# A change to a kernel

A Trainium2 kernel in Tile for eight cores. Each change is traced through the code before it is run; then its result is given, and at the end why.

## The inputs

From the reference program:

~~~python
kernel_name = 'mk_xattn_ffn_d1_seqx_r8_f7040b'
~~~

The reference program's inputs, by name, type and shape, before any split over the cores:

~~~text
x: bfloat16 [16, 128, 256]
ctx_2048: bfloat16 [16, 128, 256]
L0_xattn_Wq: bfloat16 [512, 256]
L0_xattn_Wk: bfloat16 [256, 64]
L0_xattn_Wv: bfloat16 [256, 64]
L0_xattn_Wsk: bfloat16 [256, 64]
L0_xattn_Wsv: bfloat16 [256, 64]
L0_xattn_Wo: bfloat16 [256, 256]
L0_ffn_w1: bfloat16 [1024, 256]
L0_ffn_w2: bfloat16 [256, 1024]
~~~

## The kernel

This version passes the check below.

~~~python
import ml_dtypes
import numpy as np
import concourse.bass as bass
import concourse.tile as tile
from concourse import mybir
from concourse.libnrt import CoreAddress, get_dma_mask_from_physical, logical_to_physical_core_id
ACT = mybir.ActivationFunctionType
ALU = mybir.AluOpType
ENG = mybir.EngineType
BF = mybir.dt.bfloat16
F16 = mybir.dt.float16
F32 = mybir.dt.float32
AX = mybir.AxisListType
EPS = 1e-5
MAGIC = 1536.0
NEG = -1.0e30
MASKED = -3.0e4
RSQ8 = 1.0 / np.sqrt(8.0)
Q_CLIP, K_CLIP, SHIFT = 6.0, 2.375, 31.0
DEN_MIN, DEN_MAX = 1e-30, 1e34
ALL = [list(range(8))]
def input_shard_spec():
    eight = ("core_a", "core_b", "hbm")
    return {
        "x": (eight, None, None),
        "ctx_2048": (eight, None, None),
        "L0_ffn_w1": (eight, None),
        "L0_ffn_w2": (None, eight),
    }
def _bias_table():
    kk = np.arange(32)[:, None]
    qq = np.arange(32)[None, :]
    def lane(delta, window):
        ok = (delta >= 0) & (delta < window)
        return delta, ok
    main = [lane(32 + qq - kk, 64), lane(32 + qq - kk, 32), lane(qq - kk, 64), lane(qq - kk, 32)]
    extra = [lane(qq - kk, 64), lane(qq - kk, 32), lane(64 + qq - kk, 64), lane(64 + qq - kk, 64)]
    out = np.zeros((4, 32, 8, 3, 4, 32), np.float32)
    for h in range(32):
        slope = 2.0 ** (-8.0 * h / 32)
        for t, lanes in enumerate((main, main, extra)):
            for l, (delta, ok) in enumerate(lanes):
                out[(l + 2 * (h // 4)) % 4, :, h // 4, t, h % 4] = np.where(ok, -slope * delta - SHIFT, MASKED)
    return out.reshape(128, 3072).astype(np.float16)
def _distance_table():
    key, query = np.arange(128)[None, :], np.arange(128)[:, None]
    delta = query - key
    parts = [np.where((delta >= 0) & (delta < w), -delta, NEG) for w in (64, 32)]
    return np.concatenate(parts, axis=1).astype(np.float32)
def kernel(tc, ins, outs):
    nc = tc.nc
    out = outs[0]
    x, ctxt = ins["x"], ins["ctx_2048"]
    bias_d = nc.inline_tensor(_bias_table(), name="bias_tab")
    ident_d = nc.inline_tensor(np.eye(128, dtype=np.float32).astype(ml_dtypes.bfloat16), name="ident_tab")
    gm = np.zeros((128, 4), np.float32)
    for p in range(128):
        gm[p, (p % 32) // 8] = 1.0
    gmask_d = nc.inline_tensor(gm.astype(ml_dtypes.bfloat16), name="gmask_tab")
    dist_d = nc.inline_tensor(_distance_table(), name="dist_tab")
    with (
        tc.sbuf_pool(name="const", bufs=1) as cp,
        tc.sbuf_pool(name="work", bufs=2) as wp,
        tc.sbuf_pool(name="pexp", bufs=8) as pp,
        tc.psum_pool(name="psum", bufs=1) as ps_pool,
    ):
        def bank(shape, dtype, name, b):
            return ps_pool.tile(shape, dtype, name=name, offset=2048 * b)
        xs = cp.tile([128, 2, 256], BF, name="xs")
        cs = cp.tile([128, 2, 256], BF, name="cs")
        wq = cp.tile([128, 4, 256], BF, name="wq")
        wk = cp.tile([128, 2, 2, 64], BF, name="wk")
        wv = cp.tile([128, 2, 2, 64], BF, name="wv")
        wo = cp.tile([128, 2, 256], BF, name="wo")
        woc = cp.tile([128, 2, 257], BF, name="woc")
        ws = cp.tile([128, 2, 256], BF, name="ws")
        bt = cp.tile([128, 8, 3, 128], F16, name="bt")
        idb = cp.tile([128, 128], BF, name="idb")
        idh = cp.tile([128, 128], F16, name="idh")
        gmask = cp.tile([128, 4], BF, name="gmask")
        gmask32 = cp.tile([128, 4], F32, name="gmask32")
        qc = [cp.tile([128, 2, 128], BF, name=f"qc{b}") for b in range(2)]
        kraw = [cp.tile([128, 2, 4, 2, 32], BF, name=f"kraw{b}") for b in range(2)]
        ind = cp.tile([128, 25, 128], BF, name="ind")
        onesb = cp.tile([128, 1], BF, name="onesb")
        dn = cp.tile([128, 4, 16], F32, name="dn")
        flag = cp.tile([128, 1], F32, name="flag")
        flags = cp.tile([128, 8, 1], F32, name="flags")
        unsafe = cp.tile([128, 1], mybir.dt.int32, name="unsafe")
        mhalf = cp.tile([128, 4], F32, name="mhalf")
        ones = cp.tile([128, 128], F32, name="ones")
        warm = cp.tile([128, 512], BF, name="warm")
        dummy = cp.tile([128, 1], F32, name="dummy")
        wkx = cp.tile([128, 2, 2, 8, 4, 8], BF, name="wkx")
        vt = [cp.tile([128, 6, 8, 32], BF, name=f"vt{b}") for b in range(2)]
        actp = cp.tile([128, 2, 4, 4, 2, 32], BF, name="actp")
        kt = [cp.tile([128, 2, 4, 2, 32], BF, name=f"kt{b}") for b in range(2)]
        qb = [cp.tile([128, 2, 4, 128], BF, name=f"qb{b}") for b in range(2)]
        pv = [None, None]
        ss = cp.tile([128, 2], F32, name="ss")
        rs = cp.tile([128, 8, 2], F32, name="rs")
        wt_mine = cp.tile([128, 4, 128], BF, name="wt_mine")
        wt = cp.tile([128, 8, 4, 128], BF, name="wt")
        mine = [cp.tile([128, 256], BF, name=f"mine{b}") for b in range(2)]
        ev = [cp.tile([128, 8, 256], BF, name=f"ev{b}") for b in range(2)]
        irms = cp.tile([128, 2], F32, name="irms")
        rms = cp.tile([128, 2], F32, name="rms")
        V, S, G, T = nc.vector, nc.scalar, nc.gpsimd, nc.tensor
        with (
            tc.manual_schedule(engines={ENG.PE, ENG.Activation, ENG.DVE, ENG.Pool, ENG.SP}),
            tc.collective(
                replica_groups=ALL, shared_outs=[rs[:], wt[:], flags[:], ev[0][:], ev[1][:]], sems=8
            ) as cc,
        ):
            sem_ss, sem_wt, sem_fl = cc.sems[:3]
            btv = bias_d[:, :].rearrange("p (h t c) -> p h t c", h=8, t=3)
            nc.sync.dma_start(out=xs[:], in_=x.rearrange("b t d -> t b d"))
            S.dma_start(out=cs[:], in_=ctxt.rearrange("b t d -> t b d"))
            nc.sync.dma_start(out=idb[:], in_=ident_d[:, :])
            S.dma_start(out=wk[:, 0], in_=ins["L0_xattn_Wsk"].rearrange("(k p) c -> p k c", p=128))
            nc.sync.dma_start(out=wk[:, 1], in_=ins["L0_xattn_Wk"].rearrange("(k p) c -> p k c", p=128))
            nc.sync.dma_start(out=wq[:], in_=ins["L0_xattn_Wq"].rearrange("(k p) c -> p k c", p=128))
            nc.sync.dma_start(out=gmask[:], in_=gmask_d[:, :])
            nc.sync.dma_start(out=bt[:, 0:2], in_=btv[:, 0:2])
            nc.sync.dma_start(out=ws[:, 0], in_=ins["L0_ffn_w1"][:, :])
            nc.sync.dma_start(
                out=ws[:, 1].rearrange("p (k f) -> p k f", k=2),
                in_=ins["L0_ffn_w2"].rearrange("(k p) f -> p k f", p=128),
            )
            nc.sync.dma_start(out=bt[:, 2:4], in_=btv[:, 2:4])
            nc.sync.dma_start(out=wv[:, 0], in_=ins["L0_xattn_Wsv"].rearrange("(k p) c -> p k c", p=128))
            nc.sync.dma_start(out=wv[:, 1], in_=ins["L0_xattn_Wv"].rearrange("(k p) c -> p k c", p=128))
            nc.sync.dma_start(out=bt[:, 4:8], in_=btv[:, 4:8])
            nc.sync.dma_start(out=wo[:], in_=ins["L0_xattn_Wo"].rearrange("(k p) c -> p k c", p=128))
            V.memset(warm[:].bitcast(F32), 0.0)
            V.memset(dummy[:], 0.0)
            for b in range(2):
                V.memset(vt[b][:].rearrange("p t h d -> p (t h d)").bitcast(F32), 0.0)
            S.activation(out=dummy[:], in_=dummy[:], func=ACT.Exp)
            G.memset(mhalf[:, 0:2], -0.5)
            G.memset(mhalf[:, 2:4], 0.5)
            G.memset(ones[:], 1.0)
            G.memset(onesb[:], 1.0)
            blocks = (1, 2, 3, 0, 2, 3)
            cols = [16 * (i % 2) for i in blocks]
            def init_v(b):
                for ty, lo, n in ((0, 0, 4), (1, 0, 4), (2, 0, 4), (3, 0, 2), (4, 3, 1), (5, 2, 1)):
                    for l in range(lo, lo + n) if n < 4 else (None,):
                        r = slice(0, 128) if l is None else slice(32 * l, 32 * l + 32)
                        G.memset(vt[b][r, ty, :, cols[ty] + 8 : cols[ty] + 9], 1.0)
            for src in range(2):
                G.memset(actp[:, src, :, :, 1 - src], 0.0)
            init_v(0)
            def expand_k(s, eng):
                eng(
                    out=wkx[:, s].rearrange("p k h g d -> p (k h) g d"),
                    in_=wk[:, s].rearrange("p k (h d) -> p (k h) d", d=8).unsqueeze(2).broadcast_to([128, 16, 4, 8]),
                )
            S.copy(out=idh[:], in_=idb[:])
            expand_k(0, S.copy)
            def wake(n, bk):
                t = bank([128, 512], F32, f"wake{wake.n}", bk)
                wake.n += 1
                for _ in range(n):
                    T.matmul(t[:], warm[:, 0:128], warm[:], start=True, stop=True, skip_group_check=True)
            wake.n = 0
            wake(6, 2)
            mvs, rstd, xn, xc, xh = [], [], [], [], []
            for b in range(2):
                st = wp.tile([128, V.BN_STATS_DIM], F32, name=f"st{b}")
                mv = cp.tile([128, 3], F32, name=f"mv{b}")
                V.bn_stats(out=st[:], in_=xs[:, b])
                V.bn_aggr(out=mv[:, 0:2], in_=st[:])
                V.tensor_scalar(out=mv[:, 2:3], in0=mv[:, 1:2], scalar1=EPS, scalar2=None, op0=ALU.add)
                r = cp.tile([128, 1], F32, name=f"rstd{b}")
                G.tensor_tensor(out=r[:], in0=mv[:, 2:3], in1=mhalf[:, 0:1], op=ALU.pow)
                mvs.append(mv)
                rstd.append(r)
                xn.append(cp.tile([128, 256], BF, name=f"xn{b}"))
                xc.append(cp.tile([128, 257], F32, name=f"xc{b}"))
                xh.append(cp.tile([128, 2, 257], BF, name=f"xh{b}"))
                if b == 0:
                    expand_k(1, G.tensor_copy)
            G.tensor_copy(out=gmask32[:], in_=gmask[:])
            init_v(1)
            tpc = bank([128, 4, 128], BF, "tpc", 4)
            for b in range(2):
                for c in range(2):
                    T.transpose(tpc[:, 2 * b + c], cs[:, b, c * 128 : c * 128 + 128], idb[:])
            S.copy(out=actp[:, 0, :, :, 0], in_=tpc[:].rearrange("p n (c t) -> p n c t", c=4))
            wake(1, 2)
            def norm(b):
                V.tensor_scalar(
                    out=xn[b][:], in0=xs[:, b], scalar1=mvs[b][:, 0:1], scalar2=rstd[b][:, 0:1], op0=ALU.subtract, op1=ALU.mult
                )
            turned = {}
            def norm_turn_a(b):
                turned[b] = bank([128, 2, 128], BF, f"tpx{b}", (2, 5)[b])
                for c in range(2):
                    T.transpose(turned[b][:, c], xn[b][:, c * 128 : c * 128 + 128], idb[:])
            def norm_turn_b(b, eng):
                eng(out=actp[:, 1, 2 * b : 2 * b + 2, :, 1], in_=turned[b][:].rearrange("p k (c t) -> p k c t", c=4))
            def act(b, s, kc):
                return actp[:, s, 2 * b + kc, :, s]
            kps, qps = {}, {}
            kbanks = [bank([128, 1, 2, 128], F32, "kp00", 0), None]
            qbanks = [bank([128, 1, 128], F32, "qp00", 1), None]
            kbanks[1] = bank([128, 3, 128], F32, "kq01", 4)
            kps[0, 0], qps[0, 0] = kbanks[0][:, 0], qbanks[0][:, 0:1]
            kps[0, 1], qps[0, 1] = kbanks[1][:, 0:2], kbanks[1][:, 2:3]
            kp1 = bank([128, 2, 2, 128], F32, "kp1", 7)
            qp1 = bank([128, 2, 128], F32, "qp1", 6)
            for ch in range(2):
                kps[1, ch], qps[1, ch] = kp1[:, ch], qp1[:, ch : ch + 1]
            def proj_kq(b, ch, s):
                kp, qp = kps[b, ch], qps[b, ch]
                def keys():
                    for kc in range(2):
                        T.matmul(
                            kp[:, s],
                            wkx[:, s, kc, 4 * ch : 4 * ch + 4].rearrange("p h g d -> p (h g d)"),
                            act(b, s, kc),
                            start=(kc == 0), stop=(kc == 1), skip_group_check=True,
                        )
                if s == 0:
                    keys()
                for kc in range(2):
                    T.matmul(
                        qp[:, 0], wq[:, 2 * s + kc, ch * 128 : ch * 128 + 128], act(b, s, kc),
                        start=(s == 0 and kc == 0 and (b == 0 or ch == 0)), stop=(s == 1 and kc == 1),
                        skip_group_check=True,
                    )
                if s == 1:
                    keys()
            def evac_k(b, ch):
                S.activation(
                    out=kraw[b][:, ch].rearrange("p c s k -> p s c k"),
                    in_=kps[b, ch].rearrange("p s (c k) -> p s c k", k=32), func=ACT.Copy, scale=RSQ8,
                )
            def clip_k(b, ch):
                V.tensor_scalar(
                    out=kt[b][:, ch].rearrange("p c s k -> p (c s k)"), in0=kraw[b][:, ch].rearrange("p c s k -> p (c s k)"),
                    scalar1=K_CLIP, scalar2=-K_CLIP, op0=ALU.min, op1=ALU.max,
                )
            def clip_q(b, ch):
                V.tensor_scalar(
                    out=qc[b][:, ch], in0=qps[b, ch][:, 0], scalar1=Q_CLIP, scalar2=-Q_CLIP, op0=ALU.min, op1=ALU.max
                )
            def mask_q(b, ch, n=4):
                V.tensor_tensor(
                    out=qb[b][:, ch, 0:n],
                    in0=qc[b][:, ch].unsqueeze(1).broadcast_to([128, n, 128]),
                    in1=gmask[:, 0:n].unsqueeze(2).broadcast_to([128, n, 128]),
                    op=ALU.mult,
                )
                for g in range(n, 4):
                    G.tensor_scalar(
                        out=qb[b][:, ch, g], in0=qc[b][:, ch], scalar1=gmask32[:, g : g + 1], scalar2=0.0, op0=ALU.mult, op1=ALU.add
                    )
            marks = []
            def mark(o, x, c, op):
                marks.append(lambda: V.tensor_scalar(out=o, in0=x, scalar1=c, scalar2=0.0, op0=op, op1=ALU.add))
            for b in range(2):
                for lo, n, x, c in (
                    (0, 2, qc[b][:].rearrange("p c q -> p (c q)"), 0.99 * Q_CLIP),
                    (4, 4, kt[b][:].rearrange("p h c s k -> p (h c s k)"), 0.99 * K_CLIP),
                ):
                    for e, op in ((0, ALU.is_ge), (1, ALU.is_le)):
                        at = 12 * b + lo + n * e
                        mark(ind[:, at : at + n].rearrange("p c q -> p (c q)"), x, c * (1 - 2 * e), op)
            def fill():
                if marks:
                    marks.pop(0)()
            def mark_den():
                d = dn[:].rearrange("p b h -> p (b h)")
                V.tensor_scalar(out=ind[:, 24, 0:64], in0=d, scalar1=DEN_MIN, scalar2=0.0, op0=ALU.is_lt, op1=ALU.add)
                V.tensor_scalar(out=ind[:, 24, 64:128], in0=d, scalar1=DEN_MAX, scalar2=0.0, op0=ALU.is_gt, op1=ALU.add)
            counts = []
            def count(lo, hi, bk):
                if lo == 0:
                    counts.append(bank([128, 1], F32, "count", bk))
                for c in range(lo, hi):
                    T.matmul(
                        counts[0][:], ind[:, c], onesb[:], start=(c == 0), stop=(c == 24), skip_group_check=True
                    )
            def flag_set():
                V.tensor_scalar(out=flag[:], in0=counts[0][:], scalar1=0.5, scalar2=None, op0=ALU.is_ge)
            def flag_share():
                inc = cc.remote_dma_broadcast_einops(flags[:], flag[:], remote_sem=sem_fl, repeat="R p f -> S p R f")
                cc.wait_inc(sem_fl, inc, acquire=[flags[:]])
            def flag_total():
                st_flag.append(bank([128, 8], F32, "flagsum", 7))
                T.matmul(st_flag[0][:], ones[:], flags[:, :, 0], start=True, stop=True)
            st_flag = []
            def flag_read():
                V.tensor_reduce(out=unsafe[:], in_=st_flag[0][:], axis=AX.X, op=ALU.max)
            vps = {}
            def proj_v(b):
                vps[b] = vp = bank([128, 3, 64], F32, f"vp{b}", 4 + b)
                for i in range(3):
                    for s in range(2):
                        for kc in range(2):
                            T.matmul(
                                vp[:, i],
                                actp[:, s, 2 * b + kc, i : i + 2].rearrange("p c l t -> p (c l t)"),
                                wv[:, s, kc],
                                start=(s == 0 and kc == 0), stop=(s == 1 and kc == 1),
                            )
            def evac_v(b):
                vp = vps[b]
                V.tensor_copy(
                    out=vt[b][:, 0:3:2, :, 16:24], in_=vp[:, 0:3:2].rearrange("p i (h d) -> p i h d", d=8)
                )
                V.tensor_copy(out=vt[b][:, 1, :, 0:8], in_=vp[:, 1].rearrange("p (h d) -> p h d", d=8))
                for ty, l, m, n in ((3, 0, 0, 2), (4, 3, 0, 1), (5, 2, 2, 1)):
                    V.tensor_copy(
                        out=vt[b][32 * l : 32 * l + 32 * n, ty, :, cols[ty] : cols[ty] + 8],
                        in_=vp[32 * m : 32 * m + 32 * n, 0].rearrange("p (h d) -> p h d", d=8),
                    )
            pes = {}
            def scores(u):
                b, ch, jp = u // 4, (u // 2) % 2, u % 2
                ps = bank([128, 2, 512], F32, f"sc{u}", (2, 0)[u % 2])
                for jj in range(2):
                    for l in (0, 2):
                        k = 32 * ((l + 2 * jj) % 4)
                        src = bt[k : k + 64, ch * 4 + jp * 2 + jj]
                        T.matmul(
                            ps[32 * l : 32 * l + 64, jj],
                            idh[k : k + 64, k : k + 64],
                            bass.AP(src.tensor, src.offset, [src.ap[0], [128, 2], [128, 2], [1, 128]]),
                            start=True, stop=False, skip_group_check=True, tile_position=(k, 32 * l),
                        )
                for t in range(3):
                    for jj in range(2):
                        j = jp * 2 + jj
                        r = slice(32 * j, 32 * j + 32)
                        i = t + 1
                        T.matmul(
                            ps[:, jj, 128 * t : 128 * t + 128],
                            kt[b][r, ch, t : t + 2].rearrange("p c s k -> p (c s k)"),
                            qb[b][r, ch, :, 32 * i : 32 * i + 32],
                            start=False, stop=True, skip_group_check=True, tile_position=(32 * j, 0),
                        )
                for jj in range(2):
                    j = jp * 2 + jj
                    r = slice(32 * j, 32 * j + 32)
                    for l, c, src, i in ((0, 0, 0, 0), (1, 0, 1, 0), (2, 1, 0, 3), (3, 0, 0, 2)):
                        T.matmul(
                            ps[32 * l : 32 * l + 32, jj, 384:512],
                            kt[b][r, ch, c, src],
                            qb[b][r, ch, :, 32 * i : 32 * i + 32],
                            start=False, stop=True, skip_group_check=True, tile_position=(32 * j, 32 * l),
                        )
                scps[u] = ps
            scps = {}
            def exps(u):
                ps = scps[u]
                pe = pp.tile([128, 2, 4, 128], BF, name="pe")
                S.activation(
                    out=pe[:].rearrange("p a b c -> p (a b c)"), in_=ps[:].rearrange("p a b -> p (a b)"), func=ACT.Exp
                )
                pes[u] = pe
            def values(u0):
                b, ch = u0 // 4, (u0 // 2) % 2
                pvt = pv[ch]
                for t in (0, 3, 1, 2, 4, 5):
                    for j in range(4):
                        T.matmul(
                            pvt[32 * j : 32 * j + 32, blocks[t] // 2].rearrange("p g q -> p (g q)"),
                            vt[b][:, t, ch * 4 + j],
                            pes[u0 + j // 2][:, j % 2, min(t, 3)],
                            start=(t in (0, 1)), stop=(t in (3, 5)), skip_group_check=True, tile_position=(0, 32 * j),
                        )
            ots = {}
            heads = {}
            def heads_a(b, ch):
                tq = wp.tile([128, 2, 4, 2, 16], F32, name="tq")
                V.transpose(
                    out=tq[:].rearrange("p t g s d -> p (t g s d)"), in_=pv[ch][:].rearrange("p t g q -> p (t g q)")
                )
                heads[b, ch] = [tq]
            def heads_b(b, ch):
                G.tensor_copy(out=dn[:, 2 * b + ch].rearrange("p (t g s) -> p t g s", t=2, g=4), in_=heads[b, ch][0][:, :, :, :, 8])
            def heads_r(b, ch):
                rc = wp.tile([128, 2, 2, 4, 1], F32, name="rc")
                V.reciprocal(
                    out=rc[:].rearrange("p t s g o -> p t s (g o)"), in_=heads[b, ch][0][:, :, :, :, 8].rearrange("p t g s -> p t s g")
                )
                heads[b, ch].append(rc)
            def heads_c(b, ch, eng=V):
                tq, rc = heads[b, ch]
                on = wp.tile([128, 2, 2, 4, 8], BF, name="on")
                for t in range(2):
                    eng.tensor_tensor(
                        out=on[:, t], in0=tq[:, t, :, :, 0:8].rearrange("p g s d -> p s g d"),
                        in1=rc[:, t].broadcast_to([128, 2, 4, 8]), op=ALU.mult,
                    )
                heads[b, ch].append(on)
            def heads_d(b, ch):
                ot = wp.tile([128, 128], BF, name=f"ot{ch}")
                V.transpose(out=ot[:], in_=heads[b, ch][2][:].rearrange("p t s g d -> p (t s g d)"))
                ots[b, ch] = ot
            def weights_sumsq():
                for w in range(2):
                    sq = wp.tile([128, 256], BF, name="sq")
                    S.activation(out=sq[:], in_=ws[:, w], func=ACT.Square, accum_out=ss[:, w : w + 1])
            def weights_gather():
                inc = cc.remote_dma_broadcast_einops(rs[:], ss[:], remote_sem=sem_ss, repeat="R p f -> S p R f")
                cc.wait_inc(sem_ss, inc, acquire=[rs[:]])
            ms = cp.tile([128, 2], F32, name="ms")
            tot = cp.tile([128, 2], F32, name="tot")
            def weights_sum():
                V.tensor_reduce(out=tot[:], in_=rs[:].rearrange("p r w -> p w r"), axis=AX.X, op=ALU.add)
            def weights_scale():
                tp = bank([128, 2], F32, "wtot", 7)
                T.matmul(tp[:], ones[:], tot[:], start=True, stop=True)
                V.tensor_scalar(out=ms[:], in0=tp[:], scalar1=1.0 / (1024 * 256), scalar2=EPS, op0=ALU.mult, op1=ALU.max)
                G.tensor_tensor(out=rms[:], in0=ms[:], in1=mhalf[:, 0:2], op=ALU.pow)
            wf = cp.tile([128, 4, 128], F16, name="wf")
            def weights_quant():
                for w in range(2):
                    G.tensor_scalar(
                        out=wf[:, 2 * w : 2 * w + 2].rearrange("p a b -> p (a b)"), in0=ws[:, w],
                        scalar1=rms[:, w : w + 1], scalar2=MAGIC, op0=ALU.mult, op1=ALU.add,
                    )
            def inverse_rms():
                G.tensor_tensor(out=irms[:], in0=ms[:], in1=mhalf[:, 2:4], op=ALU.pow)
            def weights_turn():
                wtr.append(bank([128, 4, 128], F16, "wtr", 4))
                for c in range(4):
                    T.transpose(wtr[0][:, c], wf[:, c], idh[:])
            wtr = []
            def weights_clip():
                tp = wtr[0]
                wc = wp.tile([128, 4, 128], F16, name="wc")
                V.tensor_scalar(out=wc[:], in0=tp[:], scalar1=MAGIC + 1.0, scalar2=MAGIC - 1.0, op0=ALU.min, op1=ALU.max)
                wtr.append(wc)
            def weights_share():
                wc = wtr[1]
                V.tensor_scalar(out=wt_mine[:], in0=wc[:], scalar1=-MAGIC, scalar2=None, op0=ALU.add)
                inc = cc.remote_dma_broadcast_einops(
                    wt[:].rearrange("p r c f -> p r (c f)"), wt_mine[:].rearrange("p c f -> p (c f)"),
                    remote_sem=sem_wt, repeat="R p f -> S p R f",
                )
                cc.wait_inc(sem_wt, inc, acquire=[wt[:]])
            wsum = cp.tile([128, 2], F32, name="wsum")
            def sum_wo():
                jw = wp.tile([128, 256], BF, name="jw")
                for c in range(2):
                    V.tensor_scalar(
                        out=jw[:], in0=wo[:, c], scalar1=1.0, scalar2=0.0, op0=ALU.mult, op1=ALU.add, accum_out=wsum[:, c : c + 1]
                    )
            def center_wo():
                wneg = wp.tile([128, 2], F32, name="wneg")
                G.tensor_scalar(out=wneg[:], in0=wsum[:], scalar1=-1.0 / 256.0, scalar2=0.0, op0=ALU.mult, op1=ALU.add)
                for c in range(2):
                    G.tensor_scalar(
                        out=woc[:, c, 0:256], in0=wo[:, c], scalar1=wneg[:, c : c + 1], scalar2=1.0, op0=ALU.add, op1=ALU.mult
                    )
                    G.tensor_scalar(
                        out=woc[:, c, 256:257], in0=wneg[:, c : c + 1], scalar1=-1.0, scalar2=0.0, op0=ALU.mult, op1=ALU.add
                    )
            def center_x(b):
                nm = wp.tile([128, 1], F32, name="nm")
                G.tensor_scalar(out=nm[:], in0=mvs[b][:, 0:1], scalar1=-1.0, scalar2=0.0, op0=ALU.mult, op1=ALU.add)
                G.tensor_copy(out=xc[b][:, 256:257], in_=mvs[b][:, 0:1])
                G.tensor_scalar(out=xc[b][:, 0:256], in0=xs[:, b], scalar1=nm[:], scalar2=1.0, op0=ALU.add, op1=ALU.mult)
                G.tensor_copy(out=xh[b][:, 0], in_=xc[b][:])
            def center_low(b):
                G.tensor_tensor(out=xh[b][:, 1], in0=xc[b][:], in1=xh[b][:, 0], op=ALU.subtract)
            st = [dict(), dict()]
            def project_x(b, bk):
                st[b]["yp"] = yp = bank([128, 257], F32, f"yp{b}", bk)
                for k in range(2):
                    T.matmul(yp[:], idb[:], xh[b][:, k], start=(k == 0), stop=False)
            def project(b):
                for ch in range(2):
                    T.matmul(st[b]["yp"][:], ots[b, ch][:], woc[:, ch], start=False, stop=(ch == 1))
            def row_max(b):
                st[b]["c"] = c = st[b]["yp"][:, 0:256]
                st[b]["sc"] = sc = wp.tile([128, 4], F32, name="scal")
                V.tensor_reduce(out=sc[:, 0:1], in_=c, axis=AX.X, op=ALU.max, apply_absolute_value=True)
            def row_scale(b):
                sc = st[b]["sc"]
                V.tensor_scalar(
                    out=sc[:, 1:2], in0=sc[:, 0:1], scalar1=float(EPS * np.sqrt(EPS)), scalar2=1.0 / 127.0, op0=ALU.max, op1=ALU.mult
                )
            def row_inverse(b):
                sc = st[b]["sc"]
                V.reciprocal(out=sc[:, 2:3], in_=sc[:, 1:2])
            def row_quant(b, eng=V):
                sc = st[b]["sc"]
                st[b]["uq"] = uq = wp.tile([128, 256], F16, name="uq")
                if eng is S:
                    S.activation(out=uq[:], in_=st[b]["c"], func=ACT.Copy, scale=sc[:, 2:3], bias=MAGIC)
                    return
                V.tensor_scalar(out=uq[:], in0=st[b]["c"], scalar1=sc[:, 2:3], scalar2=MAGIC, op0=ALU.mult, op1=ALU.add)
            def row_square(b, eng=S):
                vs = wp.tile([128, 1], F32, name="vs")
                jk = wp.tile([128, 256], BF, name="jkv")
                if eng is V:
                    bs = wp.tile([128, V.BN_STATS_DIM], F32, name="bs")
                    mv = wp.tile([128, 2], F32, name="mvc")
                    V.bn_stats(out=bs[:], in_=st[b]["c"])
                    V.bn_aggr(out=mv[:], in_=bs[:])
                    st[b]["vs"] = (mv[:, 1:2], 1.0)
                    return
                S.activation(out=jk[:], in_=st[b]["c"], func=ACT.Square, accum_out=vs[:])
                st[b]["vs"] = (vs[:], 1.0 / 256.0)
            def row_std(b):
                (vs, n), hs = st[b]["vs"], st[b]["hs"]
                G.tensor_scalar(out=hs[:, 1:2], in0=vs, scalar1=n, scalar2=EPS, op0=ALU.mult, op1=ALU.add)
                G.tensor_tensor(out=hs[:, 2:3], in0=hs[:, 1:2], in1=mhalf[:, 0:1], op=ALU.pow)
                G.tensor_tensor(out=hs[:, 3:4], in0=hs[:, 0:1], in1=hs[:, 2:3], op=ALU.mult)
            def row_gain(b):
                st[b]["hs"] = hs = wp.tile([128, 4], F32, name="hs")
                G.tensor_tensor(out=hs[:, 0:1], in0=st[b]["sc"][:, 1:2], in1=irms[:, 0:1], op=ALU.mult)
            def row_keep(b):
                m1 = wp.tile([128, 1], F32, name="m1")
                S.copy(out=m1[:], in_=st[b]["yp"][:, 256:257])
                st[b]["x1"] = x1 = wp.tile([128, 256], F32, name="x1")
                S.activation(out=x1[:], in_=st[b]["c"], func=ACT.Identity, bias=m1[:])
            def turn(b, bk):
                st[b]["tp"] = tp = bank([128, 2, 128], F16, f"tpu{b}", bk)
                for k in range(2):
                    T.transpose(tp[:, k], st[b]["uq"][:, k * 128 : k * 128 + 128], idh[:])
            def turn_evac(b, eng):
                st[b]["uqt"] = uqt = wp.tile([128, 2, 128], BF, name="uqt")
                if eng is V:
                    V.tensor_scalar(out=uqt[:], in0=st[b]["tp"][:], scalar1=-MAGIC, scalar2=None, op0=ALU.add)
                else:
                    S.activation(out=uqt[:], in_=st[b]["tp"][:], func=ACT.Copy, bias=-MAGIC)
            def ffn_b(b, bk):
                uqt = st[b]["uqt"]
                st[b]["hp"] = []
                for hf in range(2):
                    hp = bank([128, 512], F32, f"hp{b}{hf}", bk[hf])
                    for c in range(2):
                        T.matmul(hp[:], uqt[:, c], wt[:, 4 * hf : 4 * hf + 4, c], start=(c == 0), stop=(c == 1))
                    st[b]["hp"].append(hp)
            def gelu(b):
                st[b]["hg"] = hg = wp.tile([128, 1025], F32, name="hg")
                G.memset(hg[:, 512:513], EPS)
                for hf in range(2):
                    S.activation(
                        out=hg[:, 513 * hf : 513 * hf + 512], in_=st[b]["hp"][hf][:], func=ACT.Gelu, scale=st[b]["hs"][:, 3:4]
                    )
            def absmax(b, hf):
                if hf == 0:
                    st[b]["hm"] = wp.tile([128, 2], F32, name="hm")
                V.tensor_reduce(
                    out=st[b]["hm"][:, hf : hf + 1], in_=st[b]["hg"][:, 513 * hf : 513 + 512 * hf],
                    axis=AX.X, op=ALU.max, apply_absolute_value=True,
                )
            def hidden_inverse(b):
                hm = st[b]["hm"]
                st[b]["s2"] = s2 = wp.tile([128, 3], F32, name="s2")
                V.tensor_scalar(
                    out=s2[:, 0:1], in0=hm[:, 1:2], scalar1=hm[:, 0:1], scalar2=1.0 / 127.0, op0=ALU.max, op1=ALU.mult
                )
                V.reciprocal(out=s2[:, 1:2], in_=s2[:, 0:1])
            def requant(b, parts):
                hg, s2 = st[b]["hg"], st[b]["s2"]
                st[b]["hq"] = hq = wp.tile([128, 1024], F16, name="hq")
                for eng, lo, hi in parts:
                    src = hg[:, lo + (lo >= 512) : hi + (lo >= 512)]
                    if eng is S:
                        S.activation(out=hq[:, lo:hi], in_=src, func=ACT.Copy, scale=s2[:, 1:2], bias=MAGIC)
                    else:
                        eng.tensor_scalar(
                            out=hq[:, lo:hi], in0=src, scalar1=s2[:, 1:2], scalar2=MAGIC, op0=ALU.mult, op1=ALU.add
                        )
                G.tensor_tensor(out=s2[:, 2:3], in0=s2[:, 0:1], in1=irms[:, 1:2], op=ALU.mult)
            def turn_h(b, bk):
                tps, n = [], 8 // len(bk)
                for i, k in enumerate(bk):
                    tp = bank([128, n, 128], F16, f"tph{b}{i}", k)
                    for f in range(n):
                        T.transpose(tp[:, f], st[b]["hq"][:, (n * i + f) * 128 : (n * i + f) * 128 + 128], idh[:])
                    tps.append(tp)
                st[b]["tps"] = tps
            def hq_evac(b, engs):
                st[b]["hqt"] = hqt = wp.tile([128, 8, 128], BF, name="hqt")
                n = 8 // len(engs)
                for i, eng in enumerate(engs):
                    if eng is V:
                        V.tensor_scalar(
                            out=hqt[:, n * i : n * i + n], in0=st[b]["tps"][i][:], scalar1=-MAGIC, scalar2=None, op0=ALU.add
                        )
                    else:
                        S.activation(out=hqt[:, n * i : n * i + n], in_=st[b]["tps"][i][:], func=ACT.Copy, bias=-MAGIC)
            def ffn_c(b, bk, lo=0, hi=8):
                if lo == 0:
                    st[b]["fp"] = bank([128, 256], F32, f"fp{b}", bk)
                fp = st[b]["fp"]
                for f in range(lo, hi):
                    T.matmul(fp[:], st[b]["hqt"][:, f], wt[:, f, 2:4], start=(f == 0), stop=(f == 7))
            def result(b):
                V.scalar_tensor_tensor(
                    out=mine[b][:], in0=st[b]["fp"][:], scalar=st[b]["s2"][:, 2:3], in1=st[b]["x1"][:], op0=ALU.mult, op1=ALU.add
                )
            ov = out.rearrange("(r b) t d -> b t r d", r=8)
            def send(b):
                groups = [
                    (bb, sem, lo, hi)
                    for bb, lo, hi, sem in zip(
                        (0, 0, 1, 1, 1), (1, 4, 1, 4, 6), (4, 8, 4, 6, 8), cc.sems[3:8]
                    )
                ]
                engs = [ENG.Pool, ENG.SP] if b else [ENG.Pool]
                for arm in tc.SwitchCoreId(engs, n=256):
                    rank = arm.logical % 8
                    cores = [logical_to_physical_core_id(arm.logical - rank + r, arm.node_id_4) for r in range(8)]
                    masks = [get_dma_mask_from_physical(c, cores[0]) for c in cores]
                    if rank:
                        root = CoreAddress.from_physical(cores[0])
                        cc.remote_dma(
                            ev[b][:, rank], mine[b][:], remote_sem=next(sem for bb, sem, lo, hi in groups if bb == b and lo <= rank < hi),
                            pid=root.pnc, routing_id=root.rid, dma_engine_mask=masks[rank],
                        )
                    elif b:
                        for bb, sem, lo, hi in groups:
                            if bb == 0:
                                nc.sync.dma_start(out=ov[lo // 4][:, 0], in_=mine[lo // 4][:])
                            cc.wait_inc(sem, sum(bin(m).count("1") for m in masks[lo:hi]), acquire=[ev[bb][:, lo:hi]])
                            nc.sync.dma_start(out=ov[bb][:, lo:hi], in_=ev[bb][:, lo:hi])
            norm(0)
            norm_turn_a(0)
            norm_turn_b(0, V.tensor_copy)
            norm(1)
            proj_kq(0, 0, 0)
            proj_kq(0, 1, 0)
            proj_kq(0, 0, 1)
            proj_kq(0, 1, 1)
            norm_turn_a(1)
            proj_kq(1, 0, 0)
            proj_kq(1, 1, 0)
            evac_k(0, 0)
            clip_q(0, 0)
            mask_q(0, 0, 3)
            clip_k(0, 0)
            evac_k(0, 1)
            clip_q(0, 1)
            norm_turn_b(1, S.copy)
            weights_sumsq()
            weights_gather()
            clip_k(0, 1)
            mask_q(0, 1, 3)
            scores(0)
            exps(0)
            proj_kq(1, 0, 1)
            proj_kq(1, 1, 1)
            scores(1)
            evac_k(1, 0)
            evac_k(1, 1)
            exps(1)
            clip_q(1, 0)
            mask_q(1, 0, 2)
            clip_q(1, 1)
            mask_q(1, 1, 2)
            weights_sum()
            clip_k(1, 0)
            clip_k(1, 1)
            scores(2)
            exps(2)
            center_x(0)
            proj_v(0)
            sum_wo()
            evac_v(0)
            scores(3)
            exps(3)
            fill()
            fill()
            weights_scale()
            weights_quant()
            center_low(0)
            pv[0] = bank([128, 2, 4, 32], F32, "pv0", 6)
            pv[1] = bank([128, 2, 4, 32], F32, "pv1", 7)
            values(0)
            scores(4)
            exps(4)
            proj_v(1)
            fill()
            fill()
            heads_a(0, 0)
            fill()
            fill()
            heads_r(0, 0)
            fill()
            heads_c(0, 0)
            scores(5)
            exps(5)
            evac_v(1)
            heads_d(0, 0)
            heads_b(0, 0)
            fill()
            weights_turn()
            weights_clip()
            center_wo()
            center_x(1)
            center_low(1)
            weights_share()
            scores(6)
            exps(6)
            values(2)
            scores(7)
            exps(7)
            heads_a(0, 1)
            heads_r(0, 1)
            heads_c(0, 1)
            heads_d(0, 1)
            heads_b(0, 1)
            inverse_rms()
            values(4)
            project_x(0, 5)
            project(0)
            heads_a(1, 0)
            values(6)
            S.activation(out=dummy[:], in_=dummy[:], func=ACT.Gelu)
            wake(2, 3)
            heads_r(1, 0)
            row_max(0)
            heads_c(1, 0, G)
            heads_a(1, 1)
            row_scale(0)
            heads_r(1, 1)
            row_inverse(0)
            row_quant(0, S)
            row_square(0)
            row_gain(0)
            row_std(0)
            heads_b(1, 0)
            turn(0, 4)
            turn_evac(0, S)
            heads_c(1, 1)
            heads_d(1, 0)
            heads_d(1, 1)
            heads_b(1, 1)
            project_x(1, 1)
            project(1)
            mark_den()
            ffn_b(0, (4, 0))
            gelu(0)
            row_max(1)
            row_scale(1)
            row_gain(1)
            row_inverse(1)
            row_quant(1)
            turn(1, 6)
            count(0, 25, 7)
            row_square(1, V)
            row_std(1)
            turn_evac(1, V)
            absmax(0, 0)
            flag_set()
            flag_share()
            ffn_b(1, (2, 3))
            absmax(0, 1)
            hidden_inverse(0)
            row_keep(0)
            gelu(1)
            requant(0, ((V, 384, 512), (G, 0, 384), (S, 512, 896), (G, 896, 1024)))
            wake(2, 6)
            absmax(1, 0)
            turn_h(0, (4, 0))
            flag_total()
            absmax(1, 1)
            hq_evac(0, (S, S))
            hidden_inverse(1)
            requant(1, ((V, 0, 512), (G, 640, 1024), (V, 512, 640)))
            flag_read()
            ffn_c(0, 6)
            turn_h(1, (5, 1, 4, 0))
            row_keep(1)
            result(0)
            hq_evac(1, (S, S, V, V))
            send(0)
            ffn_c(1, 2)
            result(1)
            send(1)
            assert not marks
        def attend_exactly(sp, b, dist):
            qs = sp.tile([128, 2, 4, 128], BF, name="qs")
            vs = sp.tile([128, 2, 64], BF, name="vs_rows")
            oh = sp.tile([128, 256], BF, name="oh")
            vp = bank([128, 2, 64], F32, "vp_rows", 4)
            for s in range(2):
                for kc in range(2):
                    for c in range(4):
                        T.matmul(
                            vp[32 * c : 32 * c + 32, s], act(b, s, kc)[:, c], wv[:, s, kc],
                            start=(kc == 0), stop=(kc == 1), tile_position=(0, 32 * c), skip_group_check=True,
                        )
            V.tensor_copy(out=vs[:], in_=vp[:])
            for ch in range(2):
                qp = bank([128, 1, 128], F32, "qp_rows", 5)
                for kc in range(4):
                    T.matmul(
                        qp[:, 0], wq[:, kc, ch * 128 : ch * 128 + 128], act(b, kc // 2, kc % 2), start=(kc == 0), stop=(kc == 3)
                    )
                V.tensor_tensor(
                    out=qs[:, ch], in0=qp[:].broadcast_to([128, 4, 128]),
                    in1=gmask[:].unsqueeze(2).broadcast_to([128, 4, 128]), op=ALU.mult,
                )
            for h in range(32):
                ch, j, g = h // 16, (h // 4) % 4, h % 4
                r = slice(32 * j, 32 * j + 32)
                sp_ = bank([128, 2, 128], F32, "s_rows", h % 2)
                for s in range(2):
                    T.matmul(
                        sp_[:, s], qs[r, ch, g], kraw[b][r, ch, :, s], start=True, stop=True, tile_position=(32 * j, 0)
                    )
                t = sp.tile([128, 256], F32, name="t_rows")
                V.scalar_tensor_tensor(
                    out=t[:], in0=dist[:], scalar=float(2.0 ** (-8.0 * h / 32)), in1=sp_[:].rearrange("p s k -> p (s k)"),
                    op0=ALU.mult, op1=ALU.add,
                )
                m = sp.tile([128, 4], F32, name="m_rows")
                V.tensor_reduce(out=m[:, 0:1], in_=t[:], axis=AX.X, op=ALU.max)
                V.tensor_scalar(out=m[:, 1:2], in0=m[:, 0:1], scalar1=-1.0, scalar2=None, op0=ALU.mult)
                p = sp.tile([128, 256], BF, name="p_rows")
                S.activation(out=p[:], in_=t[:], func=ACT.Exp, bias=m[:, 1:2], accum_out=m[:, 2:3])
                V.reciprocal(out=m[:, 3:4], in_=m[:, 2:3])
                tp = bank([128, 2, 128], BF, "pt_rows", 2 + h % 2)
                for s in range(2):
                    T.transpose(tp[:, s], p[:, 128 * s : 128 * s + 128], idb[:])
                pt = sp.tile([128, 2, 128], BF, name="pt")
                V.tensor_copy(out=pt[:], in_=tp[:])
                op = bank([128, 8], F32, "o_rows", 6 + h % 2)
                for s in range(2):
                    hk = h // 4
                    T.matmul(op[:], pt[:, s], vs[:, s, 8 * hk : 8 * hk + 8], start=(s == 0), stop=(s == 1))
                V.tensor_scalar(out=oh[:, 8 * h : 8 * h + 8], in0=op[:], scalar1=m[:, 3:4], scalar2=None, op0=ALU.mult)
            for ch in range(2):
                tp = bank([128, 128], BF, "ot_rows", 5)
                T.transpose(tp[:], oh[:, 128 * ch : 128 * ch + 128], idb[:])
                ots[b, ch] = sp.tile([128, 128], BF, name=f"ot_rows{ch}")
                V.tensor_copy(out=ots[b, ch][:], in_=tp[:])
        need = nc.values_load(unsafe[0:1, 0:1], min_val=0, max_val=128)
        with tc.If(need > 0, preferred_fallthrough_block=False):
            with tc.sbuf_pool(name="exact", bufs=2) as sp:
                dist = sp.tile([128, 256], F32, name="dist")
                nc.sync.dma_start(out=dist[:], in_=dist_d[:, :])
                for b in range(2):
                    attend_exactly(sp, b, dist)
                    project_x(b, 5)
                    project(b)
                    row_max(b)
                    row_square(b)
                    row_scale(b)
                    row_gain(b)
                    row_std(b)
                    row_inverse(b)
                    row_quant(b)
                    turn(b, 4)
                    turn_evac(b, V)
                    row_keep(b)
                    ffn_b(b, (0, 1))
                    gelu(b)
                    absmax(b, 0)
                    absmax(b, 1)
                    hidden_inverse(b)
                    requant(b, ((V, 0, 512), (V, 512, 1024)))
                    turn_h(b, (2, 3))
                    hq_evac(b, (V, V))
                    ffn_c(b, 6)
                    result(b)
                with tc.collective(replica_groups=ALL, shared_outs=[ev[0][:], ev[1][:]], sems=2) as again:
                    for b in range(2):
                        inc = again.remote_dma_broadcast_einops(
                            ev[b][:], mine[b][:], remote_sem=again.sems[b], repeat="R p f -> S p R f"
                        )
                        again.wait_inc(again.sems[b], inc, acquire=[ev[b][:]])
                        nc.sync.dma_start(out=ov[b], in_=ev[b][:])
~~~

## The check

Each version is built for the chip and then run in the instruction-level simulator with its race detector on. The run must end, and the outputs must be finite and agree with the reference within bounds. A version can fail by a data race, a semaphore race, a deadlock, NaN or inf, wrong values, a read of memory that it has not written, or a refusal by the build. The simulator fills memory that was never written with NaN and refuses most reads of bytes that still belong to an earlier tile. Tile gives a tile its slot at its first write; tiles of one tag take their slots in the order in which the code first writes them, while other ready work may be reordered; a deadlock over slots is found when the kernel is built.

## Change 1, to the kernel above

~~~diff
--- before.py
+++ after.py
@@ -16,7 +16,7 @@
 NEG = -1.0e30
 MASKED = -3.0e4
 RSQ8 = 1.0 / np.sqrt(8.0)
-Q_CLIP, K_CLIP, SHIFT = 6.0, 2.375, 31.0
+Q_CLIP, K_CLIP, SHIFT = 6.0, 2.375, 250.0
 DEN_MIN, DEN_MAX = 1e-30, 1e34
 ALL = [list(range(8))]
 def input_shard_spec():
@@ -725,19 +725,19 @@
             heads_a(1, 1)
             row_scale(0)
             heads_r(1, 1)
+            heads_b(1, 0)
+            heads_b(1, 1)
+            project_x(1, 1)
             row_inverse(0)
             row_quant(0, S)
             row_square(0)
             row_gain(0)
             row_std(0)
-            heads_b(1, 0)
             turn(0, 4)
             turn_evac(0, S)
             heads_c(1, 1)
             heads_d(1, 0)
             heads_d(1, 1)
-            heads_b(1, 1)
-            project_x(1, 1)
             project(1)
             mark_den()
             ffn_b(0, (4, 0))
~~~

### Trace

1. The hunks, in order.
 - Hunk 1: `SHIFT` goes from 31.0 to 250.0. It enters only `_bias_table`, hence the fp16 table loaded into `bt` and the scores in PSUM.
 - Hunk 2: `heads_b(1, 0)`, `heads_b(1, 1)` and `project_x(1, 1)` move up, ahead of `row_inverse(0)`. This touches `dn`, tag `tq`, `xh[1]`, PSUM bank 1 and the GpSimd and TensorE queues.

2. Hunk 2, GpSimd queue. The order becomes `heads_c(1, 0, G)`, `heads_b(1, 0)`, `heads_b(1, 1)`, `row_gain(0)`, `row_std(0)`. Could `heads_b(1, 1)` block something its own input needs? It reads the `tq` that `heads_a(1, 1)` writes on VectorE. That write needs `values(6)` and the second `tq` slot.
 - Slots of `tq` (bufs=2): (0,0) takes 0, (0,1) takes 1, (1,0) takes 0, (1,1) takes 1. Slot 1 is freed by `heads_r(0, 1)`, `heads_c(0, 1)` and `heads_b(0, 1)`, all earlier on their queues.
 - VectorE reaches `heads_a(1, 1)` after `row_max(0)`, which needs only `project(0)`. None of these waits on `row_gain(0)`, so no cycle forms.

3. Hunk 2, TensorE and bank 1. `project_x(1, 1)` allocates `yp1` at offset 2048 and writes 257 fp32, or 1028 bytes, inside one bank. The last holder is `sc7`, at bank 0 with 4096 bytes, thus banks 0 and 1. Its only reader is `exps(7)`, earlier on ScalarE.
 - `values(6)`, already ahead on TensorE, consumes `pes[7]` and so needs that same exp.
 - `xh[1]` is written by `center_x(1)` and `center_low(1)`, long before on GpSimd.
 - Between `project_x(1, 1)` and `project(1)` TensorE does only `turn(0, 4)`, in bank 4. No `start` hits bank 1, so the open group keeps its written-bits.
 Hunk 2 closes on those lines.

4. Hunk 1, table values. Unmasked entries become `-slope * delta - 250`, representable in fp16; masked ones stay at -3e4. What is the largest score? Each head has 8 dimensions, queries clipped to 6.0 and keys to 2.375, so the dot product is at most 8 × 6 × 2.375 = 114. The largest exponent is 114 − 250 = −136, and exp(−136) is about 1e-59. That lies below the smallest fp32 subnormal, about 1.4e-45, and bf16 has the same exponent range. Every `pe` element is therefore 0, whatever the inputs.

5. Following the zeros. `values` multiplies `vt` (ones at column 8 or 24) by zeros, so `pv` is all 0, denominators included. `heads_a` transposes it into `tq`. Then `V.reciprocal(out=rc..., in_=...[:, :, :, :, 8]...)` divides by 0 and gives inf. `heads_c` multiplies `tq[..., 0:8]` = 0 by inf, giving NaN in `on`. This starts with `heads_r(0, 0)` on every core and every schedule.

6. Does a guard stop it? `DEN_MIN` is not applied before the reciprocal. `mark_den` only records `is_lt` 1e-30 into `ind[:, 24]`. The NaN goes on through `ots`, `project`, `row_max`, `gelu` and `result` into `mine`, and `send(1)` writes it to `out`.

7. Does the fallback run? For each of the 128 columns the count is at least 1, so `flag` is 1 on all partitions. The ones-matmul gives 128 per rank, and `unsafe` is 128, exactly within `max_val=128`. `need > 0` is true.
 - `attend_exactly` uses `kraw`, unclipped queries, and a max-subtracted softmax on `dist`; `SHIFT` does not appear there. For a row, the maximum entry gives exp(0) = 1, so that denominator is at least 1.
 - `ots`, `yp` (fresh `start`), `mine` and `ev` are rewritten and `out` is stored again. The final values should therefore be finite and close to the reference.

8. So does the transient inf count? The final outputs may well be repaired, but inf and NaN certainly arise in `rc`, `on` and everything after, and are even stored in `out` before the repair. The printed check names NaN or inf as a failure in its own right. Whether the simulator inspects intermediate results is not shown in the kernel, and the Trainium skill does not say.

9. Weighing. The reordering is sound; its riskiest access is the earlier write to bank 1, closed by `exps(7)` standing before it. The constant makes every fast-path denominator exactly zero, certain on every schedule. The first fault met would be inf from `heads_r(0, 0)`, then NaN from `heads_c(0, 0)`, before the fallback can act. The forecast is a failure for non-finite values on the way; the main chance of passing is that only the final, repaired outputs are inspected.

Verdict before the run: it produces NaN or inf (chance of passing: 33 in 100).

### Result

The version produced NaN or inf.

~~~text
concourse.bass_interp.WorkerFailure: Worker process crashed during simulation: 1 (exit code 1), 2 (exit code 1), 3 (exit code 1), 4 (exit code 1), 5 (exit code 1), 6 (exit code 1), 7 (exit code 1), 8 (exit code 1)
Worker 1 raised bass_rust.NonfiniteError: rc_500 has 8192 nonfinite elements, 100%
(The other workers' errors are in this exception's `raised`, and on stderr.)
~~~

## Trying a fix

Step 5 found it: `rc_500` is an `rc` tile from `heads_r`, wholly nonfinite because every denominator is 0. A `[128, 2, 2, 4, 1]` fp32 tile has 2048 elements; `heads_c` reads `rc[:, t]` broadcast to `[128, 2, 4, 8]`, which is 8192 elements, so the printed count is likely that of this read. `SHIFT` must keep the exponentials above underflow.

~~~diff
--- before.py
+++ after.py
@@ -17,5 +17,5 @@
 MASKED = -3.0e4
 RSQ8 = 1.0 / np.sqrt(8.0)
-Q_CLIP, K_CLIP, SHIFT = 6.0, 2.375, 250.0
+Q_CLIP, K_CLIP, SHIFT = 6.0, 2.375, 31.0
 DEN_MIN, DEN_MAX = 1e-30, 1e34
 ALL = [list(range(8))]
~~~

With 31.0 the bias table is again that of the passing kernel, so the denominators are positive and `rc` is finite. The three moved calls stay. The hidden risk is theirs: `heads_b(1, 1)` waits for `heads_a(1, 1)` on GpSimd, and `project_x(1, 1)` takes bank 1 sooner. Neither wait leads back to `row_gain(0)` or `turn(0, 4)`, and no other write enters bank 1 before `project(1)`, so a pass is expected. Chance of passing: 94 in 100.

The patched version passed the check.

The run confirms that 31.0 for `SHIFT` removes the non-finite values and that the three moved calls pass together with it; the patched version was not run on a chip. It cures the fault and adds no order. It gives up the change's whole first hunk, the larger shift. The moved calls were tested together, never singly, and no value between 31.0 and 250.0 was tried.

## Why change 1 failed

The deciding rule is the message's: a tile with non-finite values can stop the simulation, whether or not they reach `out`. Before the change, `SHIFT` at 31.0 kept the denominators above zero on the check's inputs, so `V.reciprocal` had no zero to divide by. The clips alone do not promise this: they allow a score of −114 − 31 = −145, whose exponential also underflows. `DEN_MIN` never protected `rc`: it only marks a denominator after the fact.

On a chip only the checker objects, as the code reads (not run): `mark_den` sees 0 below `DEN_MIN`, `need > 0` holds, and `attend_exactly` and the calls after it rewrite `ots`, `yp`, `mine` and `out` without `SHIFT` or the bad values.

The trace in hindsight. The forecast was right, and by the real cause: steps 4 and 5 decided it.

Step 4's "representable in fp16" is loose: fp16 steps by 0.125 just below 256, so many unmasked entries are rounded; none rounds above −250, so the bound stands.

Step 7 does not establish "`flag` is 1 on all partitions", "128 per rank" or `unsafe` at 128. `dn` has 64 values per partition; zeros set only `ind[:, 24, 0:64]`, since 0 is not above `DEN_MAX`. The denominators thus give at least 64 flagged partitions and a sum of at least 64, and the clip marks may add more. `need > 0` still holds.

Step 8's open doubt is settled: the simulator stops on intermediate values. Step 7's repaired output was never reached in the failing run. Steps 2 and 3 are supported by the patched version, which keeps the moved calls and passed.

To carry over. When a softmax shift constant changes, bound each row's largest exponent and check whether any denominator can underflow to zero before a reciprocal. A later fallback that rewrites the output does not prevent a checker failure on the intermediate inf.
